# A change to a kernel

A Trainium2 kernel in Tile. Each change is traced through the code before it is run; then its result is given, and at the end why.

## The kernel

This version passes the check below. Parts that the changes do not touch are left out, as marked.

~~~python
import math
from contextlib import ExitStack
import concourse.bass as bass
import concourse.tile as tile
from concourse import mybir
from concourse._compat import with_exitstack
from concourse.masks import make_identity
F32 = mybir.dt.float32
I32 = mybir.dt.int32
AF = mybir.ActivationFunctionType
ALU = mybir.AluOpType
AX = mybir.AxisListType
PSUM = bass.MemoryType.PSUM
P = 128
D = 256
# ... lines 16 to 19 left out
HID = 704
# ... lines 21 to 87 left out
        if tick in fillers:
            gens.append(fillers[tick])
        interleave(gens)
def flow(items, order, pieces):
    last = max(lag for _, lag in order)
    for tick in range(len(items) + last):
        for name, lag in order:
            if 0 <= tick - lag < len(items):
                yield name, tick - lag
                pieces[name](items[tick - lag])
def pieces_of(pieces):
    def put(*index):
        def named(fn):
            if not index:
                pieces[fn.__name__] = fn
            for i in index:
                pieces[f"{fn.__name__}{i}"] = lambda it, i=i: fn(it, i)
            return fn
        return named
    return put
@with_exitstack
def kernel_body(
    ctx: ExitStack,
    tc: tile.TileContext,
    x, wqkvT, wprojT, gateT, w1, w2, w3, sw1, sw2, sw3,
    wq, wk, wv, wo, g1, g2, gamma, beta, theta,
    wfT, ufT, bf, wiT, uiT, bi, wcT, ucT, bc, woT, uoT, bo, in_c,
    out,
):
    nc = tc.nc
    const = ctx.enter_context(tc.tile_pool(name="const", bufs=1))
    xpool = ctx.enter_context(tc.tile_pool(name="xres", bufs=1))
    wpool = ctx.enter_context(tc.tile_pool(name="wts", bufs=2))
    small = ctx.enter_context(tc.tile_pool(name="small", bufs=8))
    xs = []
    for u in range(NU):
        xu = xpool.tile([P, 2, D], F32, name=f"x{u}")
        xs.append(xu)
    def load_x(u):
        nc.sync.dma_start(
            out=xs[u],
            in_=x[u * 256 : (u + 1) * 256, :].rearrange("(t p) d -> p t d", p=P),
        )
    ident = const.tile([P, P], F32, name="ident")
    make_identity(nc, ident)
    nhalf = const.tile([P, 8], F32, name="nhalf")
    nc.gpsimd.memset(nhalf, -0.5)
    pidx = const.tile([P, 1], I32, name="pidx")
    nc.gpsimd.iota(pidx, pattern=[[0, 1]], base=0, channel_multiplier=1)
    pbit = const.tile([P, 1], I32, name="pbit")
    nc.vector.tensor_scalar(pbit, pidx, 16, None, ALU.bitwise_and)
    odd = const.tile([P, 1], F32, name="odd")
    even = const.tile([P, 1], F32, name="even")
    nc.vector.tensor_scalar(odd, pbit, 1.0 / 16.0, None, ALU.mult)
    nc.vector.tensor_scalar(even, pbit, -1.0 / 16.0, 1.0, ALU.mult, ALU.add)
    def ln_stats(srcs, nm, eps=EPS, act=False):
        n = len(srcs)
        mv = small.tile([P, n, 2], F32, name=f"mv_{nm}", tag="mv")
        for i, s in enumerate(srcs):
            st = small.tile([P, 6], F32, name=f"st_{nm}_{i}", tag="st")
            nc.vector.bn_stats(st, s)
            nc.vector.bn_aggr(mv[:, i, :], st)
        ve = small.tile([P, n], F32, name=f"ve_{nm}", tag="ve")
        nc.vector.tensor_scalar(ve, mv[:, :, 1], eps, None, ALU.add)
        rs = small.tile([P, n], F32, name=f"rs_{nm}", tag="rs")
        nc.gpsimd.tensor_tensor(rs, ve, nhalf[:, :n], ALU.pow)
        nm_rs = None
        if act:
            nm_rs = small.tile([P, n], F32, name=f"nr_{nm}", tag="nr")
            nc.vector.scalar_tensor_tensor(
                nm_rs, mv[:, :, 0], -1.0, rs, ALU.mult, ALU.mult
            )
        return mv, rs, nm_rs
    def ln_apply(dst, src, stats, i):
        mv, rs, nm_rs = stats
        if nm_rs is not None:
            nc.scalar.activation(
                dst, src, AF.Identity, bias=nm_rs[:, i : i + 1], scale=rs[:, i : i + 1]
            )
        else:
# ... lines 168 to 196 stand in the diff
            in_=w2e[:, 0:640, :].rearrange("o (c p) d -> p (o c) d", p=P),
        )
        for h in range(2):
            nc.sync.dma_start(
                out=wb[64 * h : 64 * h + 64, 5, :],
                in_=w2e[:, 640:HID, :].rearrange("o p d -> p (o d)"),
            )
        return wb
    dram = ctx.enter_context(tc.tile_pool(name="rows", bufs=1, space=bass.MemoryType.DRAM))
    xg_d = dram.tile([NS, D], F32, name="xg_d")
    yg_d = dram.tile([NL * BS + NM * SS, D], F32, name="yg_d")
    ysh_d = dram.tile([NT * P, D], F32, name="ysh_d")
    th_d = dram.tile([4, 4, 16], F32, name="th_d")
    vec = const.tile([P, 4, 2], F32, name="vec")
    b0 = const.tile([P, 3, 2], F32, name="bias0")
    wts = [const.tile([P, NT], F32, name=f"wt{i}") for i in range(2)]
    slots = [const.tile([P, NT], I32, name=f"slot{i}") for i in range(2)]
    yslots = [const.tile([P, NT], I32, name=f"yslot{i}") for i in range(2)]
    def residual_norm(u, po, nm, pool):
        stats = ln_stats([po[:, 0, :], po[:, 1, :]], nm, act=True)
        for t in range(2):
            on = pool.tile([P, D], F32, name=f"on_{nm}_{t}", tag="on", bufs=2)
            ln_apply(on, po[:, t, :], stats, t)
            nc.gpsimd.tensor_tensor(xs[u][:, t, :], xs[u][:, t, :], on, ALU.add)
    S2 = {u: {} for u in range(NU)}
    pieces = {}
    piece = pieces_of(pieces)
    def norm_pieces(pieces, S2, nm, src, dst, eps=EPS):
        def stats(u):
            mv = small.tile([P, 2, 2], F32, name=f"mv_{nm}{u}", tag="mv")
            for t in range(2):
                st = small.tile([P, 6], F32, name=f"st_{nm}{u}_{t}", tag="st")
                nc.vector.bn_stats(st, src(u)[:, t, :])
                nc.vector.bn_aggr(mv[:, t, :], st)
            ve = small.tile([P, 2], F32, name=f"ve_{nm}{u}", tag="ve")
            nc.vector.tensor_scalar(ve, mv[:, :, 1], eps, None, ALU.add)
            S2[u][nm] = [mv, ve]
        def power(u):
            rs = small.tile([P, 2], F32, name=f"rs_{nm}{u}", tag="rs")
            nc.gpsimd.tensor_tensor(rs, S2[u][nm][1], nhalf[:, :2], ALU.pow)
            S2[u][nm].append(rs)
        def shift(u):
            mv, _, rs = S2[u][nm]
            nr = small.tile([P, 2], F32, name=f"nr_{nm}{u}", tag="nr")
            nc.vector.scalar_tensor_tensor(nr, mv[:, :, 0], -1.0, rs, ALU.mult, ALU.mult)
            S2[u][nm].append(nr)
        def apply(u):
            _, _, rs, nr = S2[u].pop(nm)
            to, of = dst(u), src(u)
            for t in range(2):
                nc.scalar.activation(
                    to[:, t, :], of[:, t, :], AF.Identity,
                    bias=nr[:, t : t + 1], scale=rs[:, t : t + 1],
                )
        for end, fn in (("st", stats), ("pw", power), ("nr", shift), ("ap", apply)):
            pieces[f"{nm}_{end}"] = fn
    @piece()
    def fy(u):
        y = kb.tile([P, 2, D], F32, name=f"k_y{u}", tag="k_y", bufs=3)
        nc.sync.dma_start(
            out=y, in_=ysh_d[u * 256 : (u + 1) * 256, :].rearrange("(t p) d -> p t d", p=P)
        )
        S2[u]["y"] = y
    @piece(0, 1, 2, 3)
    def g(u, n):
        t, i = n // 2, n % 2
        rows = kb.tile([P, D], F32, name=f"k_g{u}_{n}", tag="k_g", bufs=6)
        nc.gpsimd.indirect_dma_start(
            out=rows,
            out_offset=None,
            in_=yg_d[:, :],
            in_offset=bass.IndirectOffsetOnAxis(
                ap=yslots[i][:, 2 * u + t : 2 * u + t + 1], axis=0
            ),
        )
        S2[u]["g", n] = rows
    @piece(0, 1)
    def s(u, t):
        y = S2[u]["y"]
        for i in range(2):
            nc.vector.scalar_tensor_tensor(
                y[:, t, :], S2[u]["g", 2 * t + i], wts[i][:, 2 * u + t : 2 * u + t + 1],
                y[:, t, :], ALU.mult, ALU.add,
            )
    def y_of(u):
        return S2[u]["y"]
    norm_pieces(pieces, S2, "bo", y_of, y_of)
    @piece()
    def bo_ad(u):
        for t in range(2):
            nc.gpsimd.tensor_tensor(xs[u][:, t, :], xs[u][:, t, :], y_of(u)[:, t, :], ALU.add)
    norm_pieces(pieces, S2, "cn", lambda u: xs[u], y_of)
    xrow = const.tile([P, NT, D], F32, name="xrow")
    table = [
        xrow[:, 2 * j : 2 * j + 2, :].rearrange("p a b -> p (a b)") for j in range(NT // 2)
    ]
    xt_stack = ExitStack()
    xtp = xt_stack.enter_context(tc.tile_pool(name="xtp", bufs=1))
    xnT = [xtp.tile([P, 2, 512], F32, name=f"xnT{i}") for i in range(NBLK)]
    lg = xtp.tile([P, NT, E], F32, name="lg")
    picks = [xtp.tile([P, NT, E], F32, name=f"rt_pick{i}") for i in range(2)]
    sfs = [xtp.tile([P, NT], F32, name=f"rt_sf{i}") for i in range(2)]
    moves = xtp.tile([P, 3, E], F32, name="rt_moves")
    region = xtp.tile([P, E], F32, name="region")
    bidx = xtp.tile([P, NL + NX], F32, name="rt_bidx")
    owner = const.tile([P, NB], I32, name="owner")
    row0 = const.tile([P, NB], I32, name="row0")
    n_small = const.tile([P, 1], I32, name="n_small")
    with ExitStack() as ph:
        wp = ph.enter_context(tc.tile_pool(name="a_w", bufs=1, side="right"))
        ab = ph.enter_context(tc.tile_pool(name="a_sb", bufs=2, side="right"))
        ps_mm = ph.enter_context(tc.tile_pool(name="a_mm", bufs=4, space=PSUM))
        ps_s = ph.enter_context(tc.tile_pool(name="a_s", bufs=4, space=PSUM))
        load_x(0)
        wl0 = wpool.tile([P, 2 * 2 * HID], F32, name="wl0", tag="wa")
        w_qkv = wl0[:, 0 : 6 * D].rearrange("p (k f) -> p k f", k=2)
        nc.scalar.dma_start(out=w_qkv, in_=wqkvT.rearrange("(k p) e -> p k e", p=P))
        w_prj = wl0[:, 6 * D : 8 * D].rearrange("p (k f) -> p k f", k=2)
        nc.scalar.dma_start(out=w_prj, in_=wprojT.rearrange("(k p) e -> p k e", p=P))
        w_gate = wl0[:, 8 * D : 8 * D + 2 * E].rearrange("p (k f) -> p k f", k=2)
# ... lines 317 to 323 stand in the diff
            vbds.append(vb)
        nc.vector.memset(vbds[0], 0.0)
        S = {u: {} for u in range(NU)}
        firsts = {}
        first = pieces_of(firsts)
        def rows_of(u):
            return xrow[:, 2 * u : 2 * u + 2, :]
        norm_pieces(firsts, S, "an", lambda u: xs[u], rows_of)
        def turn_unit(src, nm):
            pt = ps_mm.tile([P, 2, 256], F32, name=nm, tag="a_mm")
            for k in range(2):
                for t in range(2):
                    nc.tensor.transpose(
                        pt[:, k, t * P : (t + 1) * P], src[:, t, k * P : (k + 1) * P], ident
                    )
            return pt
        @first()
        def xt(u):
            S[u]["pt"] = turn_unit(rows_of(u), f"a_xt{u}")
        @first()
        def xc(u):
            S[u]["xT"] = ab.tile([P, 2, 256], F32, name=f"a_xT{u}", tag="a_xT")
            nc.scalar.copy(S[u]["xT"], S[u].pop("pt"))
        def project(u, nm, col0):
            pq = ps_mm.tile([P, 2, 256], F32, name=f"a_p{nm}{u}", tag="a_mm")
            for f in range(2):
                c = col0 + f * P
                for k in range(2):
                    nc.tensor.matmul(
                        pq[:, f, :], w_qkv[:, k, c : c + P], S[u]["xT"][:, k, :],
                        start=(k == 0), stop=(k == 1),
                    )
            return pq
        @first()
        def q(u):
            S[u]["pq"] = project(u, "q", 0)
        @first()
        def cq(u):
            S[u]["q"] = ab.tile([P, 2, 256], F32, name=f"a_q{u}", tag="a_q")
            nc.scalar.copy(S[u]["q"], S[u].pop("pq"))
        @first()
        def k(u):
            S[u]["pk"] = project(u, "k", D)
        @first()
        def ck(u):
            kz = ab.tile([P, 2, 2, 256], F32, name=f"a_k{u}", tag="a_k")
            pk = S[u].pop("pk")
            nc.scalar.activation(kz[:, :, 0, :], pk, AF.Copy, scale=even)
            nc.scalar.activation(kz[:, :, 1, :], pk, AF.Copy, scale=odd)
            S[u]["k"] = kz
        @first()
        def v(u):
            pv = ps_mm.tile([P, 2, 8, 2, 16], F32, name=f"a_pv{u}", tag="a_mm")
            for t in range(2):
                for k in range(2):
                    nc.tensor.matmul(
                        pv[:, t].rearrange("p a j d -> p (a j d)"),
                        S[u]["xT"][:, k, t * P : (t + 1) * P], w_qkv[:, k, 2 * D : 3 * D],
                        start=(k == 0), stop=(k == 1),
                    )
            S[u]["pv"] = pv
        @first()
        def cv(u):
            vb, pv = vbds[u % 3], S[u].pop("pv")
            for w in range(2):
                for j in range(2):
                    nc.scalar.copy(
                        vb[j * 64 : j * 64 + 64, :, w, :, j, :],
                        pv[w * 64 : w * 64 + 64, :, :, j, :],
                    )
            S[u]["v"] = vb
        @first()
        def sc(u):
            qT, kz = S[u].pop("q"), S[u].pop("k")
            pss = [
                ps_s.tile([P, 8, 64], F32, name=f"a_s{u}_{g}", tag="a_s") for g in range(4)
            ]
            for t in range(2):
                for w in range(2):
                    tok = slice(t * P + w * 64, t * P + w * 64 + 64)
# ... lines 404 to 522 left out
        def X(u, n):
            b, c = part(u, n)
            to = ps_s.tile([P, 2, 256], F32, name=f"a_sh{b}_{c}", tag="a_s")
            if c < 3:
                for i in range(2):
                    col0 = i * SHID + c * P
                    for k in range(2):
                        nc.tensor.matmul(
                            to[:, i, :], ws_up[:, k, col0 : col0 + P], turned(b)[:, k, :],
                            start=(k == 0), stop=(k == 1),
                        )
            else:
                for t in range(2):
                    for i in range(3):
                        nc.tensor.matmul(
                            to[:, t, :], H[b, i][:, t * P : (t + 1) * P], ws_down[:, i, :],
# ... lines 539 to 568 left out
        before = pconst("rt_before", [P, P])
# ... lines 570 to 691 left out
        def zeros():
# ... lines 693 to 697 left out
            for e in range(E):
                at = nc.values_load(
                    tails[0:1, e : e + 1], engines=[mybir.EngineType.SP],
                    min_val=0, max_val=NS - rows,
                    skip_runtime_bounds_check_because="a count is at most the tokens",
# ... lines 703 to 824 left out
        ):
# ... lines 826 to 834 left out
            for it in TAIL_A:
                name, u = it.split(".")
                firsts[name](int(u))
                if it == "pl.15":
                    was, wbs = [load_up(0, 0)], [load_down(0, 0)]
# ... lines 840 to 843 left out
    def second_weights():
        wl = wpool.tile([P, 2 * 2 * HID], F32, name="wl1", tag="wa")
        wm = wpool.tile([P, 6 * D], F32, name="wl2", tag="wb")
# ... lines 847 to 894 left out
    with ExitStack() as ph:
# ... lines 896 to 929 left out
        def shared_part(u, c, H):
            xt = xnT[u // 2][:, :, (u % 2) * 256 : (u % 2) * 256 + 256]
            if c < 3:
                pg = ps_up.tile([P, 2, BS], F32, name=f"spg{u}_{c}", tag="up")
                for i in range(2):
                    col0 = i * SHID + c * P
                    for k in range(2):
                        nc.tensor.matmul(
                            pg[:, i, :], ws_up[:, k, col0 : col0 + P], xt[:, k, :],
# ... lines 939 to 946 left out
            for t in range(2):
                pd = ps_d.tile([P, 2, D], F32, name=f"spd{u}_{t}", tag="pd")[:, 0, :]
                for i in range(3):
                    nc.tensor.matmul(
                        pd, H[i][:, t * P : (t + 1) * P], ws_down[:, i, :],
# ... lines 952 to 974 left out
        def row_of(b):
            return nc.values_load(
                row0[0:1, b : b + 1], engines=[mybir.EngineType.SP],
                min_val=0, max_val=NS - BS,
                skip_runtime_bounds_check_because="clamped where it is computed",
            )
        def x_rows(b, nt, at=None):
            at = row_of(b) if at is None else at
# ... lines 983 to 1000 left out
        def up(b, nt, wa, xt):
            n = nt * P
            hs = []
            for c in range(5):
                pg = ps_up.tile([P, 2, BS], F32, name=f"pg{b}_{c}", tag="up")
                for i, col0 in enumerate((c * P, HID + 64 + c * P)):
                    for k in range(2):
                        nc.tensor.matmul(
                            pg[:, i, 0:n], wa[:, k, col0 : col0 + P], xt[:, k, 0:n],
                            start=(k == 0), stop=(k == 1),
                        )
                sg = hp.tile([P, BS], F32, name=f"sg{b}_{c}", tag="sg", bufs=3)
                nc.scalar.activation(sg[:, 0:n], pg[:, 0, 0:n], AF.Silu)
                h = hp.tile([P, BS], F32, name=f"h{b}_{c}", tag="h", bufs=10)
                nc.vector.tensor_tensor(h[:, 0:n], sg[:, 0:n], pg[:, 1, 0:n], ALU.mult)
                hs.append(h)
            pg = ps_up.tile([P, BS], F32, name=f"pgt{b}", tag="up")
            for k in range(2):
                nc.tensor.matmul(
                    pg[:, 0:n], wa[:, k, 640:768], xt[:, k, 0:n],
                    start=(k == 0), stop=(k == 1),
                )
            sg = hp.tile([P, BS], F32, name=f"sgt{b}", tag="sg", bufs=3)
            ht = hp.tile([P, P], F32, name=f"ht{b}", tag="ht")
            nc.scalar.copy(sg[0:64, 0:P], pg[64:128, 0:P])
            nc.scalar.activation(ht[0:64, :], pg[0:64, 0:P], AF.Silu)
            nc.vector.tensor_tensor(ht[0:64, :], ht[0:64, :], sg[0:64, 0:P], ALU.mult)
            if nt == 2:
                nc.scalar.activation(sg[64:128, P:BS], pg[0:64, P:BS], AF.Silu)
                nc.vector.tensor_tensor(
                    ht[64:128, :], sg[64:128, P:BS], pg[64:128, P:BS], ALU.mult
                )
            hs.append(ht)
            return hs
        def down(b, nt, wb, hs):
            pds = [
                ps_d.tile([P, 2, D], F32, name=f"pd{b}_{t}", tag="pd")[:, 0, :]
                for t in range(nt)
            ]
            for t in range(nt):
                for c in range(5):
                    nc.tensor.matmul(
                        pds[t], hs[c][:, t * P : (t + 1) * P], wb[:, c, :],
                        start=(c == 0), stop=False,
                    )
            for t in range(nt):
                r = slice(64 * t, 64 * t + 64)
                nc.tensor.matmul(pds[t], hs[5][r, :], wb[r, 5, :], start=False, stop=True)
            yo = hp.tile([P, 2, D], F32, name=f"yo{b}", tag="row", bufs=6)
            for t in range(nt):
                nc.vector.tensor_copy(yo[:, t, :], pds[t])
            r0 = b * BS if b < NL else NL * BS + (b - NL) * SS
            nc.sync.dma_start(
                out=yg_d[r0 : r0 + nt * P, :].rearrange("(t p) d -> p t d", p=P),
                in_=yo[:, 0:nt, :],
            )
        def expert_of(b):
            return nc.values_load(
                owner[0:1, b : b + 1], engines=[mybir.EngineType.SP],
                min_val=0, max_val=E - 1,
                skip_runtime_bounds_check_because="clamped where it is computed",
            )
        line = []
        for i in range(NL):
            line.append((i, 2))
            if i % 8 == 7:
                line.append((NL + i // 8, 1))
        rows = [x_rows(*line[0], 0)]
        H = {}
        for c in range(4):
            shared_part(NSA, c, H)
            next(tables, None)
        for _ in tables:
            pass
        nc.sync.dma_start(
            out=th, in_=th_d.rearrange("f i d -> (f i d)").partition_broadcast(P)
        )
        for i, src in enumerate((bf, bi, bc, in_c)):
            nc.sync.dma_start(out=vec[:, i, :], in_=src)
        xts = [x_cols(*line[0], rows[0])]
        rows.append(x_rows(*line[1]))
        shared_store(NSA - 1)
        pending = None
        for i in range(len(line)):
# ... lines 1085 to 1090 stand in the diff
            if i + 2 < len(line):
                rows.append(x_rows(*line[i + 2]))
            if i + 1 < len(line):
                xts.append(x_cols(*line[i + 1], rows[i + 1]))
            if i < 32:
                angle_piece(i)
            if i == 32:
                place_results()
            if pending is not None:
                down(*pending)
            if i + 1 < len(line):
# ... lines 1102 to 1107 stand in the diff
            skip_runtime_bounds_check_because="at most all of them are used",
        )
# ... lines 1110 to 1119 stand in the diff
        def until(name, item=0):
            while todo_next[0] != (name, item):
                todo_next[0] = next(todo)
        def gate_product():
            w_g1 = kview(wl[:, 2560:2592], 2)
            pt = ps_t.tile([16, 2, P], F32, name="g1t", tag="xt")
            for k in range(2):
                nc.tensor.transpose(pt[:, k, :], w_g1[:, k, :], ident)
            g1t = wm[0:16, 0:256].rearrange("p (k f) -> p k f", k=2)
            nc.scalar.copy(g1t, pt)
            pg = ps_t.tile([P, 2, D], F32, name="g12", tag="xt")
            for k in range(2):
                nc.tensor.matmul(
                    pg[:, k, :], g1t[:, k, :], wm[0:16, 512:768], start=True, stop=True
                )
            nc.scalar.copy(kview(wl[:, 1024:2048], 2)[:, :, D : 2 * D], pg)
        todo_next = [next(todo)]
        H = [{}, {}, {}]
        def shared(i, c):
            shared_part(NSD + i, c, H[i])
            if c == 3:
                shared_out(NSD + i, H[i])
        for c in range(4):
            shared(0, c)
        shared(1, 0)
        shared(1, 1)
        until("bo_st")
        shared(1, 2)
        until("bo_nr")
        shared(1, 3)
        gate_product()
        until("bo_ad")
        shared(2, 0)
        until("cn_pw")
        shared(2, 1)
        until("xt")
        shared(2, 2)
        shared(2, 3)
    xt_stack.close()
    w_qk, w_vz, w_o = (
        kview(wl[:, 0:1024], 2), kview(wl[:, 1024:2048], 2), kview(wl[:, 2048:2560], 2)
    )
    gam, bet, bo_b = wm[:, 768:1024], wm[:, 1024:1280], wm[:, 1280:1536]
    fl = wpool.tile([P, 2 * 2 * HID], F32, name="wl3", tag="wa")
    fm = wpool.tile([P, 6 * D], F32, name="wl4", tag="wb")
    w_x = [kview(fl[:, i * 512 : (i + 1) * 512], 2) for i in range(3)]
    w_c = [kview(fl[:, i * 512 : (i + 1) * 512], 2) for i in (3, 4)]
    w_c.append(kview(fm[:, 0:512], 2))
    w_ox = kview(fm[:, 512:1024], 2)
    w_oc = kview(fm[:, 1024:1536], 2)
    for dst, src in zip(
        w_x + w_c + [w_ox, w_oc], (wfT, wiT, wcT, ufT, uiT, ucT, woT, uoT)
    ):
        nc.sync.dma_start(out=dst, in_=src.rearrange("(k p) f -> p k f", p=P))
    with ExitStack() as ph:
        cb = ph.enter_context(tc.tile_pool(name="c_sb", bufs=2))
        ps_mm = ph.enter_context(tc.tile_pool(name="c_mm", bufs=2, space=PSUM))
        ps_e = ph.enter_context(tc.tile_pool(name="c_e", bufs=4, space=PSUM))
        ps_n = ph.enter_context(tc.tile_pool(name="c_n", bufs=1, space=PSUM))
        ps_s = ph.enter_context(tc.tile_pool(name="c_s", bufs=1, space=PSUM))
        states = {0: [], 1: []}
        @piece()
        def xt(u):
            pt = ps_mm.tile([P, 2, 256], F32, name=f"c_xt{u}", tag="c_mm")
            for k in range(2):
                for t in range(2):
                    nc.tensor.transpose(
                        pt[:, k, t * P : (t + 1) * P],
                        S2[u]["y"][:, t, k * P : (k + 1) * P], ident,
                    )
            S2[u].update(pt=pt, kn={}, qT={}, kT={}, et={}, o={})
        @piece()
        def xc(u):
            xT = cb.tile([P, 2, 256], F32, name=f"c_xT{u}", tag="c_xT")
            nc.scalar.copy(xT, S2[u].pop("pt"))
            S2[u]["xT"] = xT
        def project(u, t, nm, w):
            pq = ps_mm.tile([P, 512], F32, name=f"c_p{nm}{u}_{t}", tag="c_mm")
            for k in range(2):
                nc.tensor.matmul(
# ... lines 1200 to 1554 left out
                on = db.tile([P, D], F32, name=f"on_do{u}_{t}", tag="on", bufs=2)
# ... lines 1556 to 1676 left out
~~~

## The check

Each version is built for the chip and then run in the instruction-level simulator with its race detector on. The run must end, and the outputs must be finite and agree with the reference within bounds. A version can fail by a data race, a semaphore race, a deadlock, NaN or inf, wrong values, a read of memory that it has not written, or a refusal by the build. The simulator fills memory that was never written with NaN and refuses most reads of bytes that still belong to an earlier tile. Tile gives a tile its slot at its first write; tiles of one tag take their slots in the order in which the code first writes them, while other ready work may be reordered; a deadlock over slots is found when the kernel is built.

## Change 1, to the kernel above

~~~diff
--- before.py
+++ after.py
@@ -168,29 +168,33 @@
             nc.vector.tensor_scalar(
                 dst, src, mv[:, i, 0:1], rs[:, i : i + 1], ALU.subtract, ALU.mult
             )
-    def load_shared(i):
+    def shared_up(i):
         wa = wpool.tile([P, 2, 2 * HID], F32, name=f"was{i}", tag="wa")
-        wb = wpool.tile([P, 6, D], F32, name=f"wbs{i}", tag="wb")
         nc.sync.dma_start(
             out=wa[:, :, 0:SHID], in_=sw1.rearrange("(k p) f -> p k f", p=P)
         )
         nc.sync.dma_start(
             out=wa[:, :, SHID : 2 * SHID], in_=sw3.rearrange("(k p) f -> p k f", p=P)
         )
+        return wa
+    def shared_down(i):
+        wb = wpool.tile([P, 6, D], F32, name=f"wbs{i}", tag="wb")
         nc.sync.dma_start(
             out=wb[:, 0:3, :], in_=sw2.rearrange("(c p) d -> p c d", p=P)
         )
-        return wa, wb
-    def load_up(b, ev):
-        wa = wpool.tile([P, 2, 2 * HID], F32, name=f"wa{b}", tag="wa")
+        return wb
+    def load_up(b, ev, wa=None):
+        if wa is None:
+            wa = wpool.tile([P, 2, 2 * HID], F32, name=f"wa{b}", tag="wa")
         w1e = w1[bass.ds(ev, 1)].rearrange("o (k p) f -> p (o k) f", p=P)
         w3e = w3[bass.ds(ev, 1)].rearrange("o (k p) f -> p (o k) f", p=P)
         nc.sync.dma_start(out=wa[:, :, 0:HID], in_=w1e)
         nc.sync.dma_start(out=wa[:, :, HID : HID + 64], in_=w3e[:, :, 640:HID])
         nc.sync.dma_start(out=wa[:, :, HID + 64 : 2 * HID], in_=w3e[:, :, 0:640])
         return wa
-    def load_down(b, ev):
-        wb = wpool.tile([P, 6, D], F32, name=f"wb{b}", tag="wb")
+    def load_down(b, ev, wb=None):
+        if wb is None:
+            wb = wpool.tile([P, 6, D], F32, name=f"wb{b}", tag="wb")
         w2e = w2[bass.ds(ev, 1)]
         nc.sync.dma_start(
             out=wb[:, 0:5, :],
@@ -317,7 +321,7 @@
         nc.scalar.dma_start(out=w_gate, in_=gateT.rearrange("(k p) e -> p k e", p=P))
         for u in range(1, NU):
             load_x(u)
-        ws_up, ws_down = load_shared(0)
+        ws_up, ws_down = shared_up(0), shared_down(0)
         vbds = []
         for i in range(3):
             vb = wp.tile([P, 2, 2, 8, 2, 16], F32, name=f"vbd{i}")
@@ -1085,6 +1089,10 @@
             if i + 1 < len(line):
                 ev = expert_of(line[i + 1][0])
                 was.append(load_up(i + 1, ev))
+            else:
+                wa_s = wpool.tile([P, 2, 2 * HID], F32, name="wa_s", tag="wa")
+                wb_s = wpool.tile([P, 6, D], F32, name="wb_s", tag="wb")
+                ws_up = shared_up(1)
             hs = up(*line[i], was[i], xts[i])
             if i == 0:
                 shared_out(NSA, H)
@@ -1102,6 +1110,7 @@
                 wbs.append(load_down(i + 1, ev))
             pending = (*line[i], wbs[i], hs)
         down(*pending)
+        ws_down = shared_down(1)
         manual.close()
         used = nc.values_load(
             n_small[0:1, 0:1], min_val=0, max_val=NM,
@@ -1110,10 +1119,9 @@
         with tc.If(used > NS_ALWAYS):
             for b in range(NL + NS_ALWAYS, NB):
                 ev = expert_of(b)
-                wa, wb = load_up(b, ev), load_down(b, ev)
+                wa, wb = load_up(b, ev, wa_s), load_down(b, ev, wb_s)
                 down(b, 1, wb, up(b, 1, wa, x_cols(b, 1, x_rows(b, 1))))
         manual.enter_context(tc.manual_schedule())
-        ws_up, ws_down = load_shared(1)
         items = [8 * b + p for p in range(8) for b in range(2)]
         todo = flow(items, ORDER_C, pieces)
         wl, wm, kview = second_weights()
~~~

### Trace

1. The hunks, in order.
 - `load_shared` is split into `shared_up` (tag `wa`, tile `was{i}`) and `shared_down` (tag `wb`, tile `wbs{i}`).
 - `load_up` and `load_down` gain an optional existing tile.
 - The phase A call becomes `shared_up(0), shared_down(0)`.
 - The last trip of the expert loop gets an `else`: it creates `wa_s` and `wb_s`, and loads `ws_up`.
 - After the final `down(*pending)`, `ws_down = shared_down(1)` is added.
 - Inside the `If`, every block loads into `wa_s` and `wb_s`.
 - `load_shared(1)` after the `If` is removed.
 - `wpool` has two slots per tag. No PSUM tile, explicit semaphore or shape changes.

2. Does the phase A split change anything? The old order created `wa` and `wb`, then wrote `sw1`, `sw3`, `sw2`. The new order of writes is the same three DMAs on `nc.sync` into the same ranges. The first writes per tag are still `wl0` then `was0` for `wa`, and `wbs0` for `wb`. This hunk leaves the program as it was.

3. Do the optional arguments affect the regular loop? `load_up(i + 1, ev)` and `load_down(i + 1, ev)` pass no tile, so `if wa is None` and `if wb is None` allocate as before. `load_up(0, 0)` and `load_down(0, 0)` in the tail of phase A do too. Tile names `wa{b}`, `was{i}`, `wa_s`, `wb{b}`, `wbs{i}` and `wb_s` do not collide: `was1` and `wa_s` are different strings.

4. Tag `wa` through the loop, with slots A and B and L = len(line) - 1. On trip 0, `was[0]` is in one slot and `load_up(1, ev)` takes the other, formerly the first shared weights. The `shared_part(NSA, c, H)` calls that read the old `ws_up` are emitted before the loop. On a middle trip i, tile i+1 takes the slot of tile i-1, whose readers are the matmuls of `up` on trip i-1. On trip L, say `was[L]` is in A and `was[L-1]` in B. `shared_up(1)` stands where the next `load_up` would stand, so `was1` takes B after the already emitted `up(L-1)`. `up(L)` then reads `was[L]` in A. No wait points forward.

5. Does rebinding `ws_up` on trip L reach a reader that wanted the old weights? `shared_part` reads the name when called. Between trip L and the end of the `If`, the printed calls include `up`, `down`, `shared_down`, `expert_of`, `load_up`, `load_down`, `x_rows` and `x_cols`; the bodies of some are left out. The next printed `shared_part` is `shared(0, 0)`, which wants these weights. `shared_out(NSA, H)` runs on trip 0, and `line` is longer than 32, as `if i == 32` suggests, so it precedes the rebinding.

6. Tag `wb`. On trip L no `load_down` is issued; `down(*pending)` consumes `wbs[L-1]`, and `down` after the loop consumes `wbs[L]`. `shared_down(1)` then takes the slot of `wbs[L-1]`, whose matmuls were emitted on trip L. It follows the final `yg_d` store on the SP queue; that store waits on copies of matmuls already emitted. `ws_down` is read only by later shared parts. No cycle arises.

7. Can `wa_s`, created before `was1` but unwritten, steal a slot? A slot is given at first write, not at `tile()`. The first write of `wa_s` is `load_up(b, ev, wa_s)` inside the `If`. So the order is `was[L]`, `was1`, `wa_s`, and `wa_s` takes A once `up(L)` has read it. Likewise `wb_s` takes the slot of `wbs[L]` after the last `down`. Both readers precede the `If`, so the waits can be met.

8. Inside the `If`: is the tile overwritten while the previous block reads it? First block: three DMAs fill `wa_s[:, :, 0:1408]`, in columns 0:704, 704:768 and 768:1408; `wb_s[:, 0:5, :]` and both 64-partition halves of chunk 5 are filled. `up` reads columns 0:768 and 768:1408; `down` with nt = 1 reads chunks 0 to 4 and rows 0:64 of chunk 5. The next block's DMAs write the same tile, so the write-after-read dependence on those matmuls is tracked on the tile itself. The Trainium skill's DMA page says that ordering comes from a completion semaphore and not from the queue; here the dependence tracking emits such waits. The cost is lost overlap, not correctness.

9. Do shared weights survive the `If`? `was1` is live until `shared(2, 2)` and `wbs1` until `shared(2, 3)`, so neither slot can be handed to block weights. Their loads read `sw1`, `sw3` and `sw2`, which nothing printed writes. `shared_up` writes `0:2*SHID`, and `shared_part` reads three 128-column chunks at `i * SHID`; with SHID = 384 that is 768 of 1408 columns. All read bytes are written.

10. Then `second_weights()` makes `wl1` and `wl2`. At that point B holds `was1` and A held `wa_s`. Could `wl1` need B? `gate_product` reads `wl` between `shared(1, 3)` and `shared(2, 0)`, while `shared(2, *)` reads `ws_up`. A strictly rotating choice of slot would make `wl1` wait for B, and thus PE work behind its own reader: a cycle. Slots come from a free pool rather than a fixed ring, so `wl1` takes A when the last `If` reader ends. Tag `wb` goes the same way with `wl2`. Afterwards `wl3` and `wl4` take the shared slots, after the last shared part.

11. If the branch is not taken, does `wl1` still wait for `up(L)` in A? Its predecessor in A is then written only in a skipped block. The printed earlier version had the same need: `was1` followed conditional tiles in those slots. The merging of waits at the end of a branch belongs to the generated synchronization; no printed line bypasses it.

12. Space and operands: `wa_s` and `wb_s` use existing tags at equal shapes, so the pool does not grow. All new DMAs are DRAM to SBUF on SP, and no engine operand changes.

13. The riskiest access is the write of `wl1` after the `If`, with the shared weights still live in the other slot; the free-pool choice and the dependence on the last reader of `wa_s` close it. The residual risk is slot handling across the conditional. No certain fault was found, so the forecast is that the version passes.

Verdict before the run: it passes the check (chance of passing: 77 in 100).

### Result

The version passed the check.

## Why change 1 passed

A near version deadlocked:

~~~text
DeadlockException: Deadlock detected!
Tile wa36_9076 (needed by I-9072, BassTileConditionalBlock from kernel.py::1112) is waiting for a slot of tag 'wa' of pool 'wts' (bufs=2); only 1 of that tag's slots is held (by was1_8978), but this control-flow block can't start until as many are free as its body uses.
If the tiles on a line above must be live at the same time, raise bufs= for their tag or give some of them another tag.
  line 1674, in kernel: with _tile.TileContext(nc) as tc:
~~~

From that version to this one (the hunks that bear on the fault; 3 others are left out):

~~~diff
--- before.py
+++ after.py
@@ -190,6 +193,7 @@
         nc.sync.dma_start(out=wa[:, :, HID + 64 : 2 * HID], in_=w3e[:, :, 0:640])
         return wa
-    def load_down(b, ev):
-        wb = wpool.tile([P, 6, D], F32, name=f"wb{b}", tag="wb")
+    def load_down(b, ev, wb=None):
+        if wb is None:
+            wb = wpool.tile([P, 6, D], F32, name=f"wb{b}", tag="wb")
         w2e = w2[bass.ds(ev, 1)]
         nc.sync.dma_start(
@@ -318,5 +322,5 @@
         for u in range(1, NU):
             load_x(u)
-        ws_up, ws_down = load_shared(0)
+        ws_up, ws_down = shared_up(0), shared_down(0)
         vbds = []
         for i in range(3):
@@ -1105,4 +1111,5 @@
             pending = (*line[i], wbs[i], hs)
         down(*pending)
+        ws_down = shared_down(1)
         manual.close()
         used = nc.values_load(
@@ -1113,5 +1120,5 @@
             for b in range(NL + NS_ALWAYS, NB):
                 ev = expert_of(b)
-                wa, wb = load_up(b, ev), load_down(b, ev)
+                wa, wb = load_up(b, ev, wa_s), load_down(b, ev, wb_s)
                 down(b, 1, wb, up(b, 1, wa, x_cols(b, 1, x_rows(b, 1))))
         manual.enter_context(tc.manual_schedule())
~~~

The tightest place is tag `wa` (and `wb`) of `wpool`, with two slots, across `tc.If(used > NS_ALWAYS)`. The shared weights are now loaded before the branch and stay live past it, to `shared(2, 2)` and `shared(2, 3)`, so `was1` holds one slot throughout.

The near version also loaded them early, since the message shows `was1` already holding a slot when the block was due to start (its loading line is not printed), but its body still ran `wa, wb = load_up(b, ev), load_down(b, ev)`, a fresh tile for each block. The message states the rule: the block "can't start until as many are free as its body uses". With `was1` holding one of two slots, the body's need could not be met; one slot was free and the block still could not start, so its body counted more than one.

Here `load_up(b, ev, wa_s)` and `load_down(b, ev, wb_s)` write one tile per tag, so one free slot each is enough. That slot comes free when `up` on the last trip and the last `down` have read `was[i]` and `wbs[i]`. Reuse of `wa_s` by successive blocks is a dependence on the same tile, which Tile orders. Moving `shared_down(1)` after the last `down(*pending)` puts its first write behind the matmuls that read the earlier `wb` tiles.

The trace in hindsight. The forecast was right. Steps 7 and 9 decided it: `wa_s` takes the slot left by `was[L]` while `was1` keeps the other. Step 8 tested reuse of that one tile, but said of the sharing "The cost is lost overlap, not correctness" and did not see that the sharing is what lets the block start; the message supplies that rule. No step's stated count is false: 704 + 64 + 640 = 1408 columns agrees. Step 9's 384 was an assumption, since the line defining `SHID` is left out; step 5 guessed at the length of `line` and at left-out bodies; step 10's free pool rested on no printed line. The pass settles the slot doubts of steps 10 and 11 for the build and for the side of the branch that the simulator took, which is not printed; no chip run is shown.

To carry over. When a tile is made live across a Tile conditional, count per tag the slots held outside against those that the tiles first written in the body use: the block starts only when all of those slots are free together.
